# Layer-norm scaling of the first chunk moved to the Vector engine, with per-group semaphores for the scale copy and the normalised result

A Trainium2 kernel in raw Bass, reviewed for correctness before it was run.

## The reference

~~~python
import numpy as np
import jax
import jax.numpy as jnp
def _softmax(x, axis=-1):
    return jax.nn.softmax(x, axis=axis)
def _gelu(x):
    return jax.nn.gelu(x, approximate=True)
def _silu(x):
    return jax.nn.silu(x)
def _sigmoid(x):
    return jax.nn.sigmoid(x)
def _layernorm(x, axis=-1, eps=1e-05):
    m = jnp.mean(x, axis=axis, keepdims=True)
    v = jnp.var(x, axis=axis, keepdims=True)
    return (x - m) / jnp.sqrt(v + eps)
def _scatter_add(tgt, idx, src, axis=0):
    return tgt.at[idx].add(src)
def _segment_sum(src, seg, n):
    return jax.ops.segment_sum(src, seg, n)
kernel_name = 'mk_metaformer_d1_conv_nchw256_r4_a75307'
def setup_inputs(seed: int=0):
    np.random.seed(seed)
    _w = jnp.asarray
    def _rec_inputs():
        import jax
        import jax.numpy as jnp
        _gk = jax.random.key(seed)
        x = -0.0002091 + 1 * jax.random.normal(jax.random.fold_in(_gk, 1), (32, 64, 56, 56), jnp.float32)
        return x
    x = _rec_inputs()
    def _L0_conv_setup():
        import jax, jax.numpy as jnp
        import numpy as np
        K = 10.0
        T = 0.1
        BN_EPS = 1e-05
        @jax.custom_vjp
        def binary_quantize(x):
            return jnp.sign(x)
        def _bq_fwd(x):
            return (jnp.sign(x), x)
        def _bq_bwd(x, g):
            return (K * T * (1.0 - jnp.tanh(x * T) ** 2) * g,)
        binary_quantize.defvjp(_bq_fwd, _bq_bwd)
        def _convalg(x, weight, gamma, beta):
            co = weight.shape[0]
            wf = weight.reshape(co, -1)
            bw = weight - wf.mean(-1).reshape(co, 1, 1, 1)
            std = jnp.std(bw.reshape(co, -1), axis=-1, ddof=1).reshape(co, 1, 1, 1)
            bw = bw / std
            sw = jax.lax.stop_gradient(2.0 ** jnp.round(jnp.log2(jnp.abs(bw).reshape(co, -1).mean(-1)))).reshape(co, 1, 1, 1)
            bwq = binary_quantize(bw) * sw
            ba = binary_quantize(x)
            y = jax.lax.conv_general_dilated(ba, bwq, window_strides=(1, 1), padding=((1, 1), (1, 1)), dimension_numbers=('NCHW', 'OIHW', 'NCHW'))
            mean = y.mean(axis=(0, 2, 3), keepdims=True)
            var = y.var(axis=(0, 2, 3), keepdims=True)
            yn = (y - mean) * jax.lax.rsqrt(var + BN_EPS)
            yn = yn * gamma.reshape(1, -1, 1, 1) + beta.reshape(1, -1, 1, 1)
            return jnp.clip(yn, -1.0, 1.0)
        key = jax.random.key(seed)
        k1, k2 = jax.random.split(key, 2)
        return {'x': jax.random.normal(k1, (32, 64, 56, 56), dtype=jnp.float32), 'weight': jax.random.normal(k2, (64, 64, 3, 3), dtype=jnp.float32) * 0.05, 'gamma': jnp.ones((64,), dtype=jnp.float32), 'beta': jnp.zeros((64,), dtype=jnp.float32)}
    _L0_conv_all = _L0_conv_setup()
    _L0_conv_in = {k: v for k, v in _L0_conv_all.items() if k in ('weight', 'gamma', 'beta')}
    del _L0_conv_all
    def _L0_ffn_setup():
        import jax, jax.numpy as jnp
        import numpy as np
        BN_EPS = 0.001
        def _bn(h, g, b, m, v):
            return g * (h - m) * jax.lax.rsqrt(v + BN_EPS) + b
        key = jax.random.key(seed)
        ks = jax.random.split(key, 8)
        B, F, Df = (64, 16, 64)
        E, H, D = (8, 64, 64)
        s1 = 1.0 / np.sqrt(Df)
        s2 = 1.0 / np.sqrt(H)
        return {'x': jax.random.normal(ks[0], (B, F, Df), jnp.float32), 'Wr': jax.random.normal(ks[1], (Df, E), jnp.float32) * s1, 'br': jnp.zeros((E,), jnp.float32), 'W1': jax.random.normal(ks[2], (E, Df, H), jnp.float32) * s1, 'b1': jnp.zeros((E, H), jnp.float32), 'g1': jnp.ones((E, H), jnp.float32), 'be1': jnp.zeros((E, H), jnp.float32), 'm1': jnp.zeros((E, H), jnp.float32), 'v1': jnp.ones((E, H), jnp.float32), 'W2': jax.random.normal(ks[3], (E, H, H), jnp.float32) * s2, 'b2': jnp.zeros((E, H), jnp.float32), 'g2': jnp.ones((E, H), jnp.float32), 'be2': jnp.zeros((E, H), jnp.float32), 'm2': jnp.zeros((E, H), jnp.float32), 'v2': jnp.ones((E, H), jnp.float32), 'Wo': jax.random.normal(ks[4], (E, H, D), jnp.float32) * s2, 'bo': jnp.zeros((E, D), jnp.float32)}
    _L0_ffn_all = _L0_ffn_setup()
    _L0_ffn_in = {k: v for k, v in _L0_ffn_all.items() if k in ('Wr', 'br', 'W1', 'b1', 'g1', 'be1', 'm1', 'v1', 'W2', 'b2', 'g2', 'be2', 'm2', 'v2', 'Wo', 'bo')}
    del _L0_ffn_all
    return {'x': x, 'L0_conv_weight': _L0_conv_in['weight'], 'L0_conv_gamma': _L0_conv_in['gamma'], 'L0_conv_beta': _L0_conv_in['beta'], 'L0_ffn_Wr': _L0_ffn_in['Wr'], 'L0_ffn_br': _L0_ffn_in['br'], 'L0_ffn_W1': _L0_ffn_in['W1'], 'L0_ffn_b1': _L0_ffn_in['b1'], 'L0_ffn_g1': _L0_ffn_in['g1'], 'L0_ffn_be1': _L0_ffn_in['be1'], 'L0_ffn_m1': _L0_ffn_in['m1'], 'L0_ffn_v1': _L0_ffn_in['v1'], 'L0_ffn_W2': _L0_ffn_in['W2'], 'L0_ffn_b2': _L0_ffn_in['b2'], 'L0_ffn_g2': _L0_ffn_in['g2'], 'L0_ffn_be2': _L0_ffn_in['be2'], 'L0_ffn_m2': _L0_ffn_in['m2'], 'L0_ffn_v2': _L0_ffn_in['v2'], 'L0_ffn_Wo': _L0_ffn_in['Wo'], 'L0_ffn_bo': _L0_ffn_in['bo']}
def reference(x, L0_conv_weight, L0_conv_gamma, L0_conv_beta, L0_ffn_Wr, L0_ffn_br, L0_ffn_W1, L0_ffn_b1, L0_ffn_g1, L0_ffn_be1, L0_ffn_m1, L0_ffn_v1, L0_ffn_W2, L0_ffn_b2, L0_ffn_g2, L0_ffn_be2, L0_ffn_m2, L0_ffn_v2, L0_ffn_Wo, L0_ffn_bo):
    import jax
    import jax.numpy as jnp
    def _L0_conv_ref(x, weight, gamma, beta):
        import jax, jax.numpy as jnp
        import numpy as np
        K = 10.0
        T = 0.1
        BN_EPS = 1e-05
        @jax.custom_vjp
        def binary_quantize(x):
            return jnp.sign(x)
        def _bq_fwd(x):
            return (jnp.sign(x), x)
        def _bq_bwd(x, g):
            return (K * T * (1.0 - jnp.tanh(x * T) ** 2) * g,)
        binary_quantize.defvjp(_bq_fwd, _bq_bwd)
        def _convalg(x, weight, gamma, beta):
            co = weight.shape[0]
            wf = weight.reshape(co, -1)
            bw = weight - wf.mean(-1).reshape(co, 1, 1, 1)
            std = jnp.std(bw.reshape(co, -1), axis=-1, ddof=1).reshape(co, 1, 1, 1)
            bw = bw / std
            sw = jax.lax.stop_gradient(2.0 ** jnp.round(jnp.log2(jnp.abs(bw).reshape(co, -1).mean(-1)))).reshape(co, 1, 1, 1)
            bwq = binary_quantize(bw) * sw
            ba = binary_quantize(x)
            y = jax.lax.conv_general_dilated(ba, bwq, window_strides=(1, 1), padding=((1, 1), (1, 1)), dimension_numbers=('NCHW', 'OIHW', 'NCHW'))
            mean = y.mean(axis=(0, 2, 3), keepdims=True)
            var = y.var(axis=(0, 2, 3), keepdims=True)
            yn = (y - mean) * jax.lax.rsqrt(var + BN_EPS)
            yn = yn * gamma.reshape(1, -1, 1, 1) + beta.reshape(1, -1, 1, 1)
            return jnp.clip(yn, -1.0, 1.0)
        return _convalg(x, weight, gamma, beta)
    def _L0_ffn_ref(x, Wr, br, W1, b1, g1, be1, m1, v1, W2, b2, g2, be2, m2, v2, Wo, bo):
        import jax, jax.numpy as jnp
        import numpy as np
        BN_EPS = 0.001
        def _bn(h, g, b, m, v):
            return g * (h - m) * jax.lax.rsqrt(v + BN_EPS) + b
        feat = jnp.mean(x, axis=0)
        w = jax.nn.softmax(feat @ Wr + br, axis=-1)
        h = jnp.einsum('bfd,edh->bfeh', x, W1) + b1
        h = jax.nn.relu(_bn(h, g1, be1, m1, v1))
        h = jnp.einsum('bfeh,ehk->bfek', h, W2) + b2
        h = jax.nn.relu(_bn(h, g2, be2, m2, v2))
        y = jnp.einsum('bfeh,ehd->bfed', h, Wo) + bo
        return jnp.einsum('bfed,fe->bfd', y, w)
    def _gn(v, G=32, eps=1e-05):
        B_, C_, H_, W_ = v.shape
        g = v.reshape(B_, G, C_ // G, H_, W_)
        m = jnp.mean(g, axis=(2, 3, 4), keepdims=True)
        s = jnp.var(g, axis=(2, 3, 4), keepdims=True)
        return ((g - m) / jnp.sqrt(s + eps)).reshape(v.shape)
    def _ln_c(v, eps=1e-06):
        m = jnp.mean(v, axis=1, keepdims=True)
        s = jnp.var(v, axis=1, keepdims=True)
        return (v - m) / jnp.sqrt(s + eps)
    def _ln_t(v, eps=1e-05):
        m = jnp.mean(v, axis=-1, keepdims=True)
        s = jnp.var(v, axis=-1, keepdims=True)
        return (v - m) / jnp.sqrt(s + eps)
    def _to_tokens(v):
        B_, C_, H_, W_ = v.shape
        return v.reshape(B_, C_, H_ * W_).transpose(0, 2, 1)
    def _from_tokens(t, like):
        B_, C_, H_, W_ = like.shape
        return t.transpose(0, 2, 1).reshape(B_, C_, H_, W_)
    x = x + _L0_conv_ref(_ln_c(x), L0_conv_weight, L0_conv_gamma, L0_conv_beta)
    t = _to_tokens(x)
    t = t + _L0_ffn_ref(_ln_t(t), L0_ffn_Wr, L0_ffn_br, L0_ffn_W1, L0_ffn_b1, L0_ffn_g1, L0_ffn_be1, L0_ffn_m1, L0_ffn_v1, L0_ffn_W2, L0_ffn_b2, L0_ffn_g2, L0_ffn_be2, L0_ffn_m2, L0_ffn_v2, L0_ffn_Wo, L0_ffn_bo)
    x = _from_tokens(t, x)
    return x
_drawn_inputs = setup_inputs
def setup_inputs(seed=0):
    import zlib
    import numpy as np
    out = dict(_drawn_inputs(seed))
    spreads = {'L0_conv_gamma': (1.0, 0.2),
     'L0_conv_beta': (0.0, 0.1),
     'L0_ffn_br': (0.0, 0.329),
     'L0_ffn_b1': (0.0, 0.52),
     'L0_ffn_g1': (1.0, 0.2),
     'L0_ffn_be1': (0.0, 0.501),
     'L0_ffn_m1': (0.0, 0.542),
     'L0_ffn_v1': (1.0, 0.6),
     'L0_ffn_b2': (0.0, 0.38),
     'L0_ffn_g2': (1.0, 0.2),
     'L0_ffn_be2': (0.0, 0.42),
     'L0_ffn_m2': (0.0, 0.359),
     'L0_ffn_v2': (1.0, 0.6),
     'L0_ffn_bo': (0.0, 0.1)}
    factors = {}
    for name, (base, spread) in spreads.items():
        noise = np.random.default_rng([zlib.crc32(name.encode()), seed]).standard_normal(out[name].shape)
        drawn = base * np.exp(spread * noise) if base else spread * noise
        out[name] = jnp.asarray(drawn.astype(out[name].dtype))
    for name, factor in factors.items():
        out[name] = (out[name] * factor).astype(out[name].dtype)
    return out
~~~

## The kernel before

This version passed the check below.

Parts that the change does not touch are left out, as marked.

~~~python
from contextlib import ExitStack
import concourse.bass as bass
from concourse import mybir
F32 = mybir.dt.float32
F32R = mybir.dt.float32r
F16 = mybir.dt.float16
BF16 = mybir.dt.bfloat16
I32 = mybir.dt.int32
ALU = mybir.AluOpType
ACT = mybir.ActivationFunctionType
AX = mybir.AxisListType
P = 128
B, C, H, W = 32, 64, 56, 56
E = 8
PAIRS = E // 2
RP = H // 2
SLOTS = RP + 1
TAPS = 9
GA = 4
KG = RP // GA
XRING = 4
G = 4
BG = B // G
NG = BG * W
UNITS = G * PAIRS
LN_EPS, BN1_EPS, BNF_EPS = 1e-5, 1e-5, 1e-3
SHIFT = 0.125
EXP_MASK = 0x7F800000
SQRT2 = 2.0 ** 0.5
class Schedule:
    def __init__(self, t, split, low_by_vector, centre, var, inv, spread, norm, feat, stack, logits, exp, gate, wb, const):
        self.t, self.split, self.low_by_vector, self.centre = t, split, low_by_vector, centre
        self.var, self.inv, self.spread, self.norm, self.feat = var, inv, spread, norm, feat
        self.stack, self.logits, self.exp, self.gate, self.wb, self.const = stack, logits, exp, gate, wb, const
def slot_group(i):
    return (0 if i == 0 else KG * i + 1), KG * (i + 1) + 1
def metaformer_kernel(nc, x, cw, gamma, beta, Wr, br, W1, b1, g1, be1, m1, v1, W2, b2, g2, be2, m2, v2, Wo, bo, out):
    with ExitStack() as ctx:
        def sb(name, shape, dt, to=ctx):
            return to.enter_context(nc.sbuf_tensor(name, shape, dt))
        def sem(name):
            return ctx.enter_context(nc.semaphore(name))
        XIN_OVER = -(-B // SLOTS)
        y = sb("y", [P, RP, B, W], F16)
        ident = sb("ident", [P, P], F32)
        ones64 = sb("ones64", [P, P], F32)
        centre = sb("centre", [P, P], F32R)
        var_ones = sb("var_ones", [P, 32], F32)
        spread = sb("spread", [P, P], F32R)
        halves = sb("halves", [P, P], F32)
        convw = sb("convw", [P, 3, 2, P], BF16)
# ... lines 52 to 62 left out
        SCALE, OFFSET, SW = bn[:, 0:1], bn[:, 1:2], bn[:, 2:3]
# ... lines 64 to 106 left out
        ps = ctx.enter_context(nc.psum_tensor("ps", [P, 8, 512], F32))
# ... lines 108 to 131 left out
        clip_done = sem("clip_done")
        x1_done = sem("x1_done")
        ph_done = sem("ph_done")
        pl_done = [sem(f"pl_done{g}") for g in range(G)]
        centre_done = sem("centre_done")
        xc_done = sem("xc_done")
        var_done = sem("var_done")
        root_steps = sem("root_steps")
        root_done = sem("root_done")
        rs_done = sem("rs_done")
        d_rs = sem("d_rs")
        rb_full = sem("rb_full")
        rb_done = sem("rb_done")
        u_done = sem("u_done")
        shi_done = sem("shi_done")
        slo_done = sem("slo_done")
        feat_done = sem("feat_done")
        logits_done = sem("logits_done")
        gate_sub = sem("gate_sub")
        gate_exp = sem("gate_exp")
        gate_done = sem("gate_done")
        wb_full = sem("wb_full")
        wb_done = sem("wb_done")
        g_full = sem("g_full")
        g_done = sem("g_done")
        x1g_done = sem("x1g_done")
# ... lines 158 to 168 left out
        stored = [[sem(f"stored{i}_{g}") for g in range(G)] for i in range(2)]
        RING2, RINGA, RINGS = 2, GA, 2 * GA
        x_pairs = x.rearrange("b c (k two) w -> b c k two w", two=2)
        N_CW, N_W2, N_FFN = 4, 4, 21
        FOLD_VAR = 4
        FOLD_TMP = 23
        FOLD_ALL = 36
        FOLD_DVE = 7
        DVE_SPREAD = 12
        HALVES = 2 * UNITS
        STEADY = Schedule(
            t=(1, 3, 7, 9),
            split=(3, 5, 9, 11),
            low_by_vector=(),
            centre=(5, 7, 11, 13),
            var=15,
            inv=17,
            spread=(20, 21, 22, 23),
            norm=(21, 21, 23, 23),
            feat=(23, 23, 25, 25),
            stack=(25, 29, 35, 39),
            logits=27, exp=28, gate=29, wb=31, const=33)
        AHEAD = Schedule(t=(0, 0, 0, 0), split=(1, 2, 3, 4), low_by_vector=(0, 1, 2, 3), centre=(2, 3, 4, 5), var=6, inv=7,
                         spread=(8, 9, 10, 11), norm=(8, 9, 10, 11), feat=(9, 10, 11, 12), stack=(12, 15, 35, 39),
                         logits=13, exp=13, gate=14, wb=15, const=33)
        LAST_AHEAD = 15
        AT_CONST = (2, 3, 8, 9)
        def groups_at(when, h):
            return [g for g in range(G) if when[g] == h]
        def x1_low(ops, eng, q, s, g):
            eng.wait_ge(ph_done, G * q + g + 1)
            ops.tensor_tensor(pl[:, g % 2, :], o[:, s, BG * g:BG * g + BG, :].rearrange("p b w -> p (b w)"),
                              ph[:, g % 2, :].bitcast(F32), ALU.subtract).then_inc(pl_done[g], 1)
        def body_of_chunks(eng, chunk):
            chunk(0, 0, 0, True, False)
            with eng.Fori(0, RP // 2 - 1) as j:
# ... lines 205 to 207 left out
        def prep_half(prep, k, s, j, last, half):
            if not last:
                prep(STEADY, k + 1, 1 - s, j + s, half)
            prep(STEADY, k, s, j, half + HALVES)
# ... lines 212 to 218 left out
        with nc.Block() as block:
            @block.sync
            def _(sp):
# ... lines 222 to 242 left out
                load_chunk(0)
                sp.wait_ge(x1_done, G + RING2)
                load_chunk(1)
                def store(k, s, g):
                    images = slice(BG * g, BG * g + BG)
                    oq = out[images, :, bass.ds(2 * k, 2), :] if not isinstance(k, int) else out[images, :, 2 * k:2 * k + 2, :]
                    sp.wait_ge(out_done, G * k + g + 2)
                    for h in range(2):
                        sp.dma_start(oq[:, :, h, :].rearrange("b c w -> c b w"),
                                     o[64 * h:64 * h + 64, s, images]).then_inc(stored[s][g], 16)
                def chunk(k, s, loads):
                    store(k, s, 0)
                    if loads:
                        sp.wait_ge(x1_done, G * k + 2 * G + RING2)
                        load_chunk(k + 2)
                    for g in range(1, G):
                        store(k, s, g)
                with sp.Fori(0, RP // 2 - 1) as j:
                    for s in range(2):
                        chunk(2 * j + s, s, True)
                chunk(RP - 2, 0, False)
                chunk(RP - 1, 1, False)
                for s in stored[0] + stored[1]:
                    sp.wait_ge(s, 32 * (RP // 2) + 16)
            @block.gpsimd
            def _(pool):
                for s, n in ((x1_done, RING2), (u_done, G)):
                    pool.sem_inc(s, n)
                nc.gpsimd.memset(ident[:], 0.0).then_inc(s_const, 1)
                nc.gpsimd.memset(halves[:], 0.0).then_inc(s_const, 1)
                nc.gpsimd.memset(ones64[:], 0.0)
                nc.gpsimd.memset(var_ones[:], 0.0)
                nc.gpsimd.memset(tmp[:, 0:P], 0.0).then_inc(s_const, 1)
                pool.wait_ge(s_const, 3)
                nc.gpsimd.affine_select(out=ident[:], in_=ident[:], compare_op=ALU.not_equal, fill=1.0, base=0,
                                        pattern=[[-1, P]], channel_multiplier=1).then_inc(s_const, 1)
                for n, base in enumerate((0, C, -C)):
                    pool.wait_ge(s_const, 4 + n)
                    nc.gpsimd.affine_select(out=halves[:], in_=halves[:], compare_op=ALU.not_equal, fill=0.5, base=base,
                                            pattern=[[-1, P]], channel_multiplier=1).then_inc(s_const, 1)
                for h in range(2):
                    pool.wait_ge(s_const, 7 + h)
                    nc.gpsimd.memset(ones64[64 * h:64 * h + 64, 64 * h:64 * h + 64], 1.0 / C).then_inc(s_const, 1)
                for h in range(2):
                    pool.wait_ge(s_const, 9 + h)
                    nc.gpsimd.memset(var_ones[64 * h:64 * h + 64, h:h + 1], 1.0 / C).then_inc(s_const, 1)
                for g in range(G):
                    pool.wait_ge(s_const, 11 + g)
                    nc.gpsimd.affine_select(out=tmp[:, 0:P].rearrange("p (h m) -> p h m", h=2), in_=tmp[:, 0:P].rearrange("p (h m) -> p h m", h=2),
                                            compare_op=ALU.not_equal, fill=-0.5, base=-32 * g,
                                            pattern=[[-1, 2], [0, C]], channel_multiplier=1).then_inc(s_const, 1)
                dma = pool.dma_start
                for i, vec in enumerate((g1, v1, b1, m1, be1, g2, v2)):
                    dma(rows[:, i, :], vec.rearrange("(o e) h -> o (e h)", o=1).broadcast_to([P, E * C])).then_inc(s_ffn, 16)
# ... lines 297 to 303 left out
                for h in range(2):
                    dma(brb[:, h, :], br.rearrange("(o e) -> o e", o=1).broadcast_to([W, E])).then_inc(s_ffn, 16)
                pool.wait_ge(s_zero, 2)
                for h in range(2):
                    dma(wr[64 * h:64 * h + 64, h, :], Wr).then_inc(s_ffn, 16)
# ... lines 309 to 311 left out
                T = nc.gpsimd
                count = [0]
                def step(ins):
                    count[0] += 1
                    ins.then_inc(f_pool, 1)
                    pool.wait_ge(f_pool, count[0])
                def inverse_root(var, first):
                    step(T.tensor_tensor(var, var, first, ALU.mult))
                    step(T.tensor_tensor(var, var, first, ALU.mult))
# ... lines 321 to 323 left out
                c1 = lambda i: cols[:, i, :]
                pool.wait_ge(s_ffn, 16 * N_FFN)
                pool.wait_ge(s_dve, DVE_SPREAD)
                step(T.tensor_scalar(r1(1), r1(1), BNF_EPS, None, ALU.add))
                step(T.tensor_scalar(r1(6), r1(6), BNF_EPS, None, ALU.add))
# ... lines 329 to 331 left out
                step(T.tensor_scalar(wr[:], wr[:], 1.0 / B, None, ALU.mult))
                pool.wait_ge(f_act, 6)
                inverse_root(r1(1), r1(3))
                inverse_root(c1(1), c1(5))
                inverse_root(r1(6), tmp[:])
                step(T.tensor_tensor(r1(6), tmp[:], r1(5), ALU.mult))
                step(T.tensor_tensor(c1(1), c1(5), c1(0), ALU.mult))
                step(T.tensor_tensor(r1(1), r1(3), r1(0), ALU.mult))
                step(T.tensor_tensor(r1(2), r1(2), r1(1), ALU.mult))
                step(T.tensor_tensor(tmp[:], wraw[:].rearrange("p e h -> p (e h)"), r1(1), ALU.mult))
                step(T.tensor_tensor(r1(2), r1(2), r1(4), ALU.add))
                step(T.tensor_tensor(c1(2), c1(2), c1(1), ALU.mult))
                step(T.tensor_tensor(bias2[:], c1(2), c1(4), ALU.add))
                step(T.tensor_scalar(negb2[:], bias2[:], -1.0, None, ALU.mult))
                for q in range(PAIRS):
                    for h in range(2):
                        half = slice(64 * h, 64 * h + 64)
                        step(T.tensor_copy(c2sel[half, q, 2 * q + h:2 * q + h + 1], bias2[half, q:q + 1]))
                w2f = w2raw[:].rearrange("p q m -> p (q m)")
                pool.wait_ge(s_w2, 16 * N_W2)
                step(T.tensor_tensor(w2f, w2f, r1(6), ALU.mult))
                def x1(q, s, j, g):
                    if g == 0:
                        pool.wait_ge(x_loaded, 32 * q + 32)
                    pool.wait_ge(stored[s][g], 32 * j + 16)
                    pool.wait_ge(clip_done, G * q + g + 1)
                    og = o[:, s, BG * g:BG * g + BG, :]
                    nc.gpsimd.tensor_tensor(og, xin[:, BG * g:BG * g + BG, :],
                                            t[:, g].rearrange("p (b w) -> p b w", w=W), ALU.add).then_inc(x1_done, 1)
                def norm(q, g):
                    pool.wait_ge(rb_done, G * q + g + 1)
                    nc.gpsimd.tensor_tensor(xc[:, g], xc[:, g], t[:, g], ALU.mult).then_inc(u_done, 1)
                def add_const(k, s, g):
                    if g == 0:
                        pool.wait_ge(g_done, k + 2)
                    og = o[:, s, BG * g:BG * g + BG, :]
                    nc.gpsimd.tensor_tensor(og, og, gconst[:, s:s + 1, :].broadcast_to([P, BG, W]), ALU.add).then_inc(x1g_done, 1)
                def prep(at, q, s, j, h):
                    for g in groups_at(at.split, h):
                        if g not in at.low_by_vector:
                            x1_low(nc.gpsimd, pool, q, s, g)
                    for g in groups_at(at.t, h):
                        x1(q, s, j, g)
                    for g in groups_at(at.norm, h):
                        norm(q, g)
                def chunk(k, s, j, first, last):
                    for n in range(UNITS):
                        unit = UNITS * k + n
                        prep_half(prep, k, s, j, last, 2 * n)
                        if n == 0:
                            pool.wait_ge(wb_done, k + 1)
                        pool.wait_ge(relu1_done, unit + 2)
                        nc.gpsimd.tensor_tensor(v[:, n % 2, 1].rearrange("p (b w) -> p b w", w=W),
                                                v[:, n % 2, 1].rearrange("p (b w) -> p b w", w=W),
                                                wb[:, s, n % PAIRS, 1:2, :].broadcast_to([P, BG, W]),
                                                ALU.mult).then_inc(v1_done, 1)
                        for g in groups_at(AT_CONST, n):
                            add_const(k, s, g)
                        prep_half(prep, k, s, j, last, 2 * n + 1)
                for h in range(LAST_AHEAD + 1):
                    prep(AHEAD, 0, 0, 0, h)
                body_of_chunks(pool, chunk)
            @block.tensor
            def _(pe):
                for s, n in ((a_conv, RINGS), (centre_done, RING2), (z2_full[0], RING2), (z2_full[1], RING2), (l3_done, RING2)):
                    pe.sem_inc(s, n)
                mm = nc.tensor.matmul
                pe.wait_ge(s_act, 2)
# ... lines 400 to 404 left out
                def centre_image(b, i):
                    pe.wait_ge(a_split, b + 1)
                    for g in range(GA):
# ... lines 408 to 410 left out
                        mm(at, centre[:], xhi[:, i % 2, lo:hi, :], start=True, stop=False)
                        mm(at, centre[:], xlo[:, i % 2, lo:hi, :], start=False, stop=True).then_inc(a_centred, 1)
                def conv_image(b, i):
                    for g in range(GA):
# ... lines 415 to 434 left out
                def layer1(k, n):
# ... lines 436 to 438 left out
                    for par in range(2):
                        pe.wait_ge(hlo_done[par], unit + 1)
                        at = ps[:, 2 * (n % 2) + par, 0:NG]
                        mm(at, w1hi[:, P * q:P * q + P], stack[:, par, g, :], start=True, stop=False)
                        mm(at, w1lo[:, P * q:P * q + P], stack[:, par, g, :], start=False, stop=True).then_inc(z1_full[par], 1)
                def layer2(k, n):
                    unit, q = UNITS * k + n, n % PAIRS
                    for par in range(2):
                        pe.wait_ge(hlo_done[par], unit + 1 + RING2)
                        pe.wait_ge((v0_done, relu1_done)[par], unit + 1)
                        at = ps[:, 4 + par, 0:NG]
# ... lines 450 to 462 left out
                def prep(at, q, s, j, h):
                    for g in groups_at(at.centre, h):
                        pe.wait_ge(pl_done[g], q + 1)
                        pe.wait_ge(xc_done, G * q + g + 1)
                        if g == 0:
                            pe.wait_ge(g_done, q + 1)
                        mm(misc[:, 0:NG], centre[:], ph[:, g % 2, :], start=True, stop=False)
                        mm(misc[:, 0:NG], centre[:], pl[:, g % 2, :], start=False, stop=True).then_inc(centre_done, 1)
                    if h == at.var:
                        pe.wait_ge(xc_done, G * q + G + 1)
                        for g in range(G):
                            last = mm(misc[32 * g:32 * g + 32, 0:NG], var_ones[:], t[:, g, :], start=True, stop=True)
                        last.then_inc(var_done, 1)
                    for g in groups_at(at.spread, h):
                        if g == 0:
                            pe.wait_ge(rs_done, q + 1)
                        else:
                            pe.wait_ge(rb_done, G * q + g)
                        r = slice(32 * g, 32 * g + 32)
                        mm(misc[:, 0:NG], spread[r, :], rhi[r, :], start=True, stop=False)
                        mm(misc[:, 0:NG], spread[r, :], rlo[r, :], start=False, stop=True).then_inc(rb_full, 1)
                    if h == at.logits:
                        pe.wait_ge(feat_done, q + 1)
                        pe.wait_ge(rb_done, G * q + G)
                        mm(misc[0:W, 0:2 * E], feat[:], wr[:].rearrange("p a e -> p (a e)"), start=True, stop=True).then_inc(logits_done, 1)
                    if h == at.wb:
                        pe.wait_ge(gate_done, q + 1)
                        for pair in range(PAIRS):
                            for par in range(2):
                                col = (2 * pair + par) * W
                                for half in range(2):
                                    e = 2 * pair + half
                                    mm(misc[64 * half:64 * half + 64, col:col + W], gate_w[:, par, e:e + 1].broadcast_to([P, C]),
                                       ident[:, 0:W], start=True, stop=True)
                        mm(misc[0:2 * E, NG:NG + W], gate_w[:].rearrange("p a e -> p (a e)"), ident[:, 0:W],
                           start=True, stop=True).then_inc(wb_full, 1)
                    if h == at.const:
                        pe.wait_ge(wb_done, q + 1)
                        mm(misc[:, 0:W], expert_const[:], wT[:], start=True, stop=True).then_inc(g_full, 1)
                def chunk(k, s, j, first, last):
                    for n in range(UNITS):
                        if n + 1 < UNITS:
                            layer1(k, n + 1)
                        elif not last:
                            layer1(k + 1, 0)
                        prep_half(prep, k, s, j, last, 2 * n)
                        layer2(k, n)
                        prep_half(prep, k, s, j, last, 2 * n + 1)
                        if n:
                            layer3(k, n - 1)
                        elif not first:
                            layer3(k - 1, UNITS - 1)
                    if last:
                        layer3(k, UNITS - 1)
                for h in range(AHEAD.logits):
                    prep(AHEAD, 0, 0, 0, h)
                pe.wait_ge(f_pool, FOLD_ALL)
                for q in range(PAIRS):
                    last = mm(ps[0:2 * E, 3, 0:C], c2sel[:, q, :], wo[:, q, :], start=(q == 0), stop=(q == PAIRS - 1))
                last.then_inc(s_pe, 1)
                pe.wait_ge(f_dve, FOLD_DVE)
                for h in range(AHEAD.logits, LAST_AHEAD + 1):
                    if h == AHEAD.wb:
                        layer1(0, 0)
                    prep(AHEAD, 0, 0, 0, h)
                body_of_chunks(pe, chunk)
            @block.scalar
            def _(act):
                for s, n in ((a_signed, RINGA), (a_kept, RINGA), (relu1_done, 1), (xc_done, 1), (g_done, 1)):
                    act.sem_inc(s, n)
                A = nc.scalar.activation
                act.wait_ge(s_dve, 6)
                A(bn[:, 8:9], bn[:, 7:8], ACT.Sqrt, scale=1.0 / (C * TAPS - 1)).then_inc(s_act, 1)
                A(cwsign[:, :, 1:4, :], cwt[0:64].rearrange("p ci ky kx -> p kx ky ci"), ACT.Sign).then_inc(s_act, 1)
                act.preload_act_table_set("natural_log_exp_and_others")
                act.wait_ge(s_pe, 1)
                A(convw[:, 0:2].rearrange("p k a m -> p (k a m)"), ps[:, 0, :], ACT.Copy)
                A(convw[:, 2].rearrange("p a m -> p (a m)"), ps[:, 1, 0:256], ACT.Copy).then_inc(s_act, 1)
                def sign_image(b, i):
                    act.wait_ge(a_conv, GA * b + GA)
                    for g in range(GA):
                        lo, hi = slot_group(g)
                        act.wait_ge(a_centred, GA * b + g + 1)
                        A(sgn[:, i % 2, lo:hi, 1:W + 1], ps[:, g, 0:(hi - lo) * W].rearrange("p (k w) -> p k w", w=W),
                          ACT.Sign).then_inc(a_signed, 1)
                def keep_image(b):
                    for g in range(GA):
                        act.wait_ge(a_conv, GA * b + g + 1 + RINGS)
                        yb = y[:, KG * g:KG * g + KG, b, :] if isinstance(b, int) else \
                            y[:, KG * g:KG * g + KG, bass.ds(b, 1), :].rearrange("p k o w -> p (k o) w")
                        A(yb, ps[:, GA + g, 0:KG * W].rearrange("p (k w) -> p k w", w=W), ACT.Copy).then_inc(a_kept, 1)
                act.wait_ge(s_zero, 2)
                sign_image(0, 0)
                def image(b, i, r, left):
                    if not isinstance(b, int) or left:
                        sign_image(b + 1, i + 1)
                    keep_image(b)
                def fold_roots():
                    act.wait_ge(f_pool, FOLD_VAR)
                    count = 0
                    for var, first in ((rows[:, 1, :], rows[:, 3, :]), (cols[:, 1, :], cols[:, 5, :]), (rows[:, 6, :], tmp[:])):
                        A(first, var, ACT.Ln).then_inc(f_act, 1)
                        act.wait_ge(f_act, count + 1)
                        A(first, first, ACT.Exp, scale=-0.5).then_inc(f_act, 1)
# ... lines 567 to 578 left out
                def relu1(k, n):
                    unit = UNITS * k + n
                    act.wait_ge(z2_full[1], unit + 1 + RING2)
                    act.wait_ge(l3_done, unit + 1)
                    A(v[:, n % 2, 1, :], ps[:, 5, 0:NG], ACT.Relu, bias=bias2[:, n % PAIRS:n % PAIRS + 1]).then_inc(relu1_done, 1)
                def prep(at, q, s, j, h):
                    for g in groups_at(at.split, h):
                        act.wait_ge(x1_done, G * q + g + 1 + RING2)
                        act.wait_ge(centre_done, G * q + g + 1)
                        A(ph[:, g % 2, :], o[:, s, BG * g:BG * g + BG, :].rearrange("p b w -> p (b w)"), ACT.Copy).then_inc(ph_done, 1)
                    for g in groups_at(at.centre, h):
                        act.wait_ge(centre_done, G * q + g + 1 + RING2)
                        act.wait_ge(slo_done, G * q + g + 1)
                        A(t[:, g], misc[:, 0:NG], ACT.Square)
                        A(xc[:, g, :], misc[:, 0:NG], ACT.Copy).then_inc(xc_done, 1)
                    for g in groups_at(at.t, h):
                        act.wait_ge(u_done, G * q + g + 1)
                        yq = y[:, q, BG * g:BG * g + BG, :] if isinstance(q, int) else \
                            y[:, bass.ds(q, 1), BG * g:BG * g + BG, :].rearrange("p o b w -> p (o b) w")
                        A(t[:, g].rearrange("p (b w) -> p b w", w=W), yq, ACT.Identity, bias=OFFSET, scale=SCALE).then_inc(t_done, 1)
                    if h == at.var:
                        act.wait_ge(var_done, q + 1)
                        A(rs[:], misc[:, 0:NG], ACT.Ln, bias=LN_EPS).then_inc(root_steps, 1)
                        act.wait_ge(root_steps, 2 * q + 1)
                        A(rs[:], rs[:], ACT.Exp, scale=-0.5).then_inc(root_steps, 1)
                        act.wait_ge(root_steps, 2 * q + 2)
                        A(sq[:], rs[:], ACT.Square).then_inc(root_done, 1)
                    for g in groups_at(at.spread, h):
                        act.wait_ge(rb_full, G * q + g + 1)
                        A(t[:, g], misc[:, 0:NG], ACT.Copy).then_inc(rb_done, 1)
                    for g in groups_at(at.stack, h):
                        act.wait_ge(u_done, G * q + g + 1 + G)
                        for par in range(2):
                            half = slice(64 * par, 64 * par + 64)
                            A(stack[half, par, g, :], xc[half, g, :], ACT.Copy, bias=SHIFT).then_inc(shi_done, 1)
                    if h == at.exp:
                        act.wait_ge(gate_sub, q + 1)
                        A(gate_e[:], gate[:], ACT.Exp).then_inc(gate_exp, 1)
                    if h == at.wb:
                        act.wait_ge(wb_full, q + 1)
                        A(wT[:], misc[0:2 * E, NG:NG + W], ACT.Copy)
                        A(wb[:, s].rearrange("p a b w -> p (a b w)"), misc[:, 0:NG], ACT.Copy).then_inc(wb_done, 1)
                    if h == at.const:
                        act.wait_ge(g_full, q + 1)
                        A(gconst[:, s, :], misc[:, 0:W], ACT.Copy).then_inc(g_done, 1)
                def chunk(k, s, j, first, last):
                    for n in range(UNITS):
                        if n + 1 < UNITS:
                            relu_hi(k, n + 1)
                        elif not last:
                            relu_hi(k + 1, 0)
                        prep_half(prep, k, s, j, last, 2 * n)
# ... lines 631 to 633 left out
                for h in range(LAST_AHEAD + 1):
                    prep(AHEAD, 0, 0, 0, h)
                relu_hi(0, 0)
                body_of_chunks(act, chunk)
            @block.vector
            def _(dve):
                V = nc.vector
# ... lines 641 to 666 left out
                def fold_parts():
# ... lines 668 to 681 left out
                    then(V.tensor_tensor(w2l, w2f, w2h.bitcast(F32), ALU.subtract))
                def split(b, i, r):
                    s4 = i % XRING
                    dve.wait_ge(s_xa[s4], 32 * (r + i // XRING) + 32)
# ... lines 686 to 724 left out
                V.scalar_tensor_tensor(out=bn[:, 5:6], in0=bn[:, 14:15], scalar=bn[:, 14:15], in1=bn[:, 5:6],
                                       op0=ALU.mult, op1=ALU.add).then_inc(a_stats, 1)
                dve.wait_ge(s_pe, 3)
                V.tensor_scalar(bn[:, 13:14], ps[:, 0, 1:2], SW, None, ALU.mult).then_inc(d_bn, 1)
                dve.wait_ge(d_bn, 1)
                V.tensor_scalar(bn[:, 10:11], var, SW, BN1_EPS, ALU.mult, ALU.add).then_inc(a_stats, 1)
                dve.wait_ge(s_act, 4)
                V.reciprocal(bn[:, 15:16], bn[:, 11:12]).then_inc(d_bn, 1)
                dve.wait_ge(d_bn, 2)
                V.tensor_scalar(bn[:, 14:15], bn[:, 15:16], SW, None, ALU.mult).then_inc(d_bn, 1)
                dve.wait_ge(d_bn, 3)
                V.tensor_scalar(SCALE, bn[:, 14:15], gb[:, 0:1], None, ALU.mult).then_inc(d_bn, 1)
                dve.wait_ge(d_bn, 4)
                V.tensor_scalar(bn[:, 14:15], mean, SCALE, None, ALU.mult).then_inc(d_bn, 1)
                dve.wait_ge(d_bn, 5)
                V.tensor_tensor(OFFSET, gb[:, 1:2], bn[:, 14:15], ALU.subtract).then_inc(s_bn, 1)
# ... lines 741 to 744 left out
                def v0(k, s, n):
                    unit, q = UNITS * k + n, n % PAIRS
                    if n == 0:
                        dve.wait_ge(wb_done, k + 1)
                    dve.wait_ge(z2_full[0], unit + 1 + RING2)
                    dve.wait_ge(l3_done, unit + 1)
                    V.scalar_tensor_tensor(out=v[:, n % 2, 0, :].rearrange("p (b w) -> p b w", w=W),
                                           in0=ps[:, 4, 0:NG].rearrange("p (b w) -> p b w", w=W), scalar=negb2[:, q:q + 1],
                                           in1=wb[:, s, q, 0:1, :].broadcast_to([P, BG, W]),
                                           op0=ALU.max, op1=ALU.mult).then_inc(v0_done, 1)
                def add_out(k, s, g):
                    dve.wait_ge(l3_done, UNITS * k + PAIRS * g + PAIRS + RING2)
                    dve.wait_ge(x1g_done, G * k + g + 1)
                    og = o[:, s, BG * g:BG * g + BG, :].rearrange("p b w -> p (b w)")
                    V.tensor_tensor(og, ps[:, 6, 0:NG], og, ALU.add).then_inc(out_done, 1)
                GATE_STEPS, RS_STEPS = 4, 3
                def prep(at, q, s, j, h):
                    for g in groups_at(at.t, h):
                        dve.wait_ge(t_done, G * q + g + 1)
                        V.tensor_scalar(t[:, g, :], t[:, g, :], 1.0, -1.0, ALU.min, ALU.max).then_inc(clip_done, 1)
                    for g in groups_at(at.split, h):
                        if g in at.low_by_vector:
                            x1_low(V, dve, q, s, g)
                    if h == at.inv:
                        dve.wait_ge(root_done, q + 1)
                        V.scalar_tensor_tensor(out=sq[:], in0=misc[:, 0:NG], scalar=LN_EPS, in1=sq[:],
                                               op0=ALU.add, op1=ALU.mult).then_inc(d_rs, 1)
                        dve.wait_ge(d_rs, RS_STEPS * q + 1)
                        V.scalar_tensor_tensor(out=rs[:], in0=sq[:], scalar=-3.0, in1=rs[:],
                                               op0=ALU.add, op1=ALU.mult).then_inc(d_rs, 1)
                        dve.wait_ge(d_rs, RS_STEPS * q + 2)
                        V.tensor_copy(rhi[:], rs[:]).then_inc(d_rs, 1)
                        dve.wait_ge(d_rs, RS_STEPS * q + 3)
                        V.tensor_tensor(rlo[:], rs[:], rhi[:].bitcast(F32), ALU.subtract).then_inc(rs_done, 1)
                    for g in groups_at(at.feat, h):
                        dve.wait_ge(u_done, G * q + g + 1 + G)
                        V.tensor_reduce(feat4[:, g, :], xc[:, g, :].rearrange("p (b w) -> p w b", w=W), AX.X, ALU.add).then_inc(d_feat, 1)
                        if g == G - 1:
                            dve.wait_ge(d_feat, G * q + G)
                            V.tensor_reduce(feat[:], feat4[:].rearrange("p g w -> p w g"), AX.X, ALU.add).then_inc(feat_done, 1)
                    for g in groups_at(at.stack, h):
                        for par in range(2):
                            half = slice(64 * par, 64 * par + 64)
                            other = slice(64 - 64 * par, 128 - 64 * par)
                            dve.wait_ge(shi_done, 2 * (G * q + g) + par + 1)
                            last = V.scalar_tensor_tensor(out=stack[other, par, g, :], in0=xc[half, g, :], scalar=SHIFT,
                                                          in1=stack[half, par, g, :].bitcast(F32), op0=ALU.add, op1=ALU.subtract)
                        last.then_inc(slo_done, 1)
                    if h == at.logits:
                        dve.wait_ge(logits_done, q + 1)
                        V.tensor_tensor(gate[:].rearrange("p a e -> p (a e)"), misc[0:W, 0:2 * E], brb[:].rearrange("p a e -> p (a e)"), ALU.add).then_inc(d_gate, 1)
                        dve.wait_ge(d_gate, GATE_STEPS * q + 1)
                        V.tensor_reduce(gate_s[:, :, 0:1], gate[:], AX.X, ALU.max).then_inc(d_gate, 1)
                        dve.wait_ge(d_gate, GATE_STEPS * q + 2)
                        V.tensor_tensor(gate[:], gate[:], gate_s[:, :, 0:1].broadcast_to([W, 2, E]), ALU.subtract).then_inc(gate_sub, 1)
                    if h == at.gate:
                        dve.wait_ge(gate_exp, q + 1)
                        V.tensor_reduce(gate_s[:, :, 0:1], gate_e[:], AX.X, ALU.add).then_inc(d_gate, 1)
                        dve.wait_ge(d_gate, GATE_STEPS * q + 3)
                        V.reciprocal(gate_s[:, :, 1:2], gate_s[:, :, 0:1]).then_inc(d_gate, 1)
                        dve.wait_ge(d_gate, GATE_STEPS * q + 4)
                        V.tensor_tensor(gate_w[0:W], gate_e[:], gate_s[:, :, 1:2].broadcast_to([W, 2, E]), ALU.mult).then_inc(gate_done, 1)
                def chunk(k, s, j, first, last):
                    for n in range(UNITS):
# ... lines 809 to 835 left out
_INS = ["x", "L0_conv_weight", "L0_conv_gamma", "L0_conv_beta", "L0_ffn_Wr", "L0_ffn_br", "L0_ffn_W1", "L0_ffn_b1",
        "L0_ffn_g1", "L0_ffn_be1", "L0_ffn_m1", "L0_ffn_v1", "L0_ffn_W2", "L0_ffn_b2", "L0_ffn_g2", "L0_ffn_be2",
        "L0_ffn_m2", "L0_ffn_v2", "L0_ffn_Wo", "L0_ffn_bo"]
def kernel(**inputs):
# ... lines 840 to 844 left out
    for name in _INS:
        a = _np.ascontiguousarray(inputs[name])
        arrays[f"in_{name}"] = a
        args.append(nc.dram_tensor(f"in_{name}", a.shape, mybir.dt.from_np(a.dtype), kind="ExternalInput").ap())
    args.append(nc.dram_tensor("out", (B, C, H, W), F32, kind="ExternalOutput").ap())
# ... lines 850 to 853 left out
~~~

## The change

Before the main loop starts, the first chunk is prepared on the `AHEAD` schedule, where the path PE spread, Scalar copy into `t`, GpSimd multiply into `xc` is pure latency. The change lets the Vector engine multiply `xc` directly by the spread scale in PSUM for the groups listed in `norm_by_vector`, which skips the copy and the slower GpSimd multiply. Steady-state chunks keep the Scalar copy and the GpSimd multiply. `rb_done` and `u_done` become one semaphore per group, so that the count for each group stays well defined whichever engine does the step.

~~~diff
--- before.py
+++ after.py
@@ -27,11 +27,13 @@
 SHIFT = 0.125
 EXP_MASK = 0x7F800000
 SQRT2 = 2.0 ** 0.5
 class Schedule:
-    def __init__(self, t, split, low_by_vector, centre, var, inv, spread, norm, feat, stack, logits, exp, gate, wb, const):
+    def __init__(self, t, split, low_by_vector, centre, var, inv, spread, norm, norm_by_vector, feat, stack,
+                 logits, exp, gate, wb, const):
         self.t, self.split, self.low_by_vector, self.centre = t, split, low_by_vector, centre
-        self.var, self.inv, self.spread, self.norm, self.feat = var, inv, spread, norm, feat
+        self.var, self.inv, self.spread, self.norm = var, inv, spread, norm
+        self.norm_by_vector, self.feat = norm_by_vector, feat
         self.stack, self.logits, self.exp, self.gate, self.wb, self.const = stack, logits, exp, gate, wb, const
 def slot_group(i):
     return (0 if i == 0 else KG * i + 1), KG * (i + 1) + 1
 def metaformer_kernel(nc, x, cw, gamma, beta, Wr, br, W1, b1, g1, be1, m1, v1, W2, b2, g2, be2, m2, v2, Wo, bo, out):
@@ -140,10 +142,10 @@
         root_done = sem("root_done")
         rs_done = sem("rs_done")
         d_rs = sem("d_rs")
         rb_full = sem("rb_full")
-        rb_done = sem("rb_done")
-        u_done = sem("u_done")
+        rb_done = [sem(f"rb_done{g}") for g in range(G)]
+        u_done = [sem(f"u_done{g}") for g in range(G)]
         shi_done = sem("shi_done")
         slo_done = sem("slo_done")
         feat_done = sem("feat_done")
         logits_done = sem("logits_done")
@@ -184,13 +186,15 @@
             var=15,
             inv=17,
             spread=(20, 21, 22, 23),
             norm=(21, 21, 23, 23),
+            norm_by_vector=(),
             feat=(23, 23, 25, 25),
             stack=(25, 29, 35, 39),
             logits=27, exp=28, gate=29, wb=31, const=33)
         AHEAD = Schedule(t=(0, 0, 0, 0), split=(1, 2, 3, 4), low_by_vector=(0, 1, 2, 3), centre=(2, 3, 4, 5), var=6, inv=7,
-                         spread=(8, 9, 10, 11), norm=(8, 9, 10, 11), feat=(9, 10, 11, 12), stack=(12, 15, 35, 39),
+                         spread=(8, 9, 10, 11), norm=(8, 9, 10, 11),
+                         norm_by_vector=(0, 1, 2, 3), feat=(9, 10, 11, 12), stack=(12, 15, 35, 39),
                          logits=13, exp=13, gate=14, wb=15, const=33)
         LAST_AHEAD = 15
         AT_CONST = (2, 3, 8, 9)
         def groups_at(when, h):
@@ -265,9 +269,9 @@
                 for s in stored[0] + stored[1]:
                     sp.wait_ge(s, 32 * (RP // 2) + 16)
             @block.gpsimd
             def _(pool):
-                for s, n in ((x1_done, RING2), (u_done, G)):
+                for s, n in ((x1_done, RING2), *((u, 1) for u in u_done)):
                     pool.sem_inc(s, n)
                 nc.gpsimd.memset(ident[:], 0.0).then_inc(s_const, 1)
                 nc.gpsimd.memset(halves[:], 0.0).then_inc(s_const, 1)
                 nc.gpsimd.memset(ones64[:], 0.0)
@@ -358,10 +362,10 @@
                     og = o[:, s, BG * g:BG * g + BG, :]
                     nc.gpsimd.tensor_tensor(og, xin[:, BG * g:BG * g + BG, :],
                                             t[:, g].rearrange("p (b w) -> p b w", w=W), ALU.add).then_inc(x1_done, 1)
                 def norm(q, g):
-                    pool.wait_ge(rb_done, G * q + g + 1)
-                    nc.gpsimd.tensor_tensor(xc[:, g], xc[:, g], t[:, g], ALU.mult).then_inc(u_done, 1)
+                    pool.wait_ge(rb_done[g], q + 1)
+                    nc.gpsimd.tensor_tensor(xc[:, g], xc[:, g], t[:, g], ALU.mult).then_inc(u_done[g], 1)
                 def add_const(k, s, g):
                     if g == 0:
                         pool.wait_ge(g_done, k + 2)
                     og = o[:, s, BG * g:BG * g + BG, :]
@@ -372,9 +376,10 @@
                             x1_low(nc.gpsimd, pool, q, s, g)
                     for g in groups_at(at.t, h):
                         x1(q, s, j, g)
                     for g in groups_at(at.norm, h):
-                        norm(q, g)
+                        if g not in at.norm_by_vector:
+                            norm(q, g)
                 def chunk(k, s, j, first, last):
                     for n in range(UNITS):
                         unit = UNITS * k + n
                         prep_half(prep, k, s, j, last, 2 * n)
@@ -475,16 +480,21 @@
                         last.then_inc(var_done, 1)
                     for g in groups_at(at.spread, h):
                         if g == 0:
                             pe.wait_ge(rs_done, q + 1)
+                        elif g - 1 in at.norm_by_vector:
+                            pe.wait_ge(u_done[g - 1], q + 2)
                         else:
-                            pe.wait_ge(rb_done, G * q + g)
+                            pe.wait_ge(rb_done[g - 1], q + 1)
                         r = slice(32 * g, 32 * g + 32)
                         mm(misc[:, 0:NG], spread[r, :], rhi[r, :], start=True, stop=False)
                         mm(misc[:, 0:NG], spread[r, :], rlo[r, :], start=False, stop=True).then_inc(rb_full, 1)
                     if h == at.logits:
                         pe.wait_ge(feat_done, q + 1)
-                        pe.wait_ge(rb_done, G * q + G)
+                        if G - 1 in at.norm_by_vector:
+                            pe.wait_ge(u_done[G - 1], q + 2)
+                        else:
+                            pe.wait_ge(rb_done[G - 1], q + 1)
                         mm(misc[0:W, 0:2 * E], feat[:], wr[:].rearrange("p a e -> p (a e)"), start=True, stop=True).then_inc(logits_done, 1)
                     if h == at.wb:
                         pe.wait_ge(gate_done, q + 1)
                         for pair in range(PAIRS):
@@ -529,8 +539,10 @@
             @block.scalar
             def _(act):
                 for s, n in ((a_signed, RINGA), (a_kept, RINGA), (relu1_done, 1), (xc_done, 1), (g_done, 1)):
                     act.sem_inc(s, n)
+                for g in AHEAD.norm_by_vector:
+                    act.sem_inc(rb_done[g], 1)
                 A = nc.scalar.activation
                 act.wait_ge(s_dve, 6)
                 A(bn[:, 8:9], bn[:, 7:8], ACT.Sqrt, scale=1.0 / (C * TAPS - 1)).then_inc(s_act, 1)
                 A(cwsign[:, :, 1:4, :], cwt[0:64].rearrange("p ci ky kx -> p kx ky ci"), ACT.Sign).then_inc(s_act, 1)
@@ -591,9 +603,9 @@
                         act.wait_ge(slo_done, G * q + g + 1)
                         A(t[:, g], misc[:, 0:NG], ACT.Square)
                         A(xc[:, g, :], misc[:, 0:NG], ACT.Copy).then_inc(xc_done, 1)
                     for g in groups_at(at.t, h):
-                        act.wait_ge(u_done, G * q + g + 1)
+                        act.wait_ge(u_done[g], q + 1)
                         yq = y[:, q, BG * g:BG * g + BG, :] if isinstance(q, int) else \
                             y[:, bass.ds(q, 1), BG * g:BG * g + BG, :].rearrange("p o b w -> p (o b) w")
                         A(t[:, g].rearrange("p (b w) -> p b w", w=W), yq, ACT.Identity, bias=OFFSET, scale=SCALE).then_inc(t_done, 1)
                     if h == at.var:
@@ -603,12 +615,13 @@
                         A(rs[:], rs[:], ACT.Exp, scale=-0.5).then_inc(root_steps, 1)
                         act.wait_ge(root_steps, 2 * q + 2)
                         A(sq[:], rs[:], ACT.Square).then_inc(root_done, 1)
                     for g in groups_at(at.spread, h):
-                        act.wait_ge(rb_full, G * q + g + 1)
-                        A(t[:, g], misc[:, 0:NG], ACT.Copy).then_inc(rb_done, 1)
+                        if g not in at.norm_by_vector:
+                            act.wait_ge(rb_full, G * q + g + 1)
+                            A(t[:, g], misc[:, 0:NG], ACT.Copy).then_inc(rb_done[g], 1)
                     for g in groups_at(at.stack, h):
-                        act.wait_ge(u_done, G * q + g + 1 + G)
+                        act.wait_ge(u_done[g], q + 2)
                         for par in range(2):
                             half = slice(64 * par, 64 * par + 64)
                             A(stack[half, par, g, :], xc[half, g, :], ACT.Copy, bias=SHIFT).then_inc(shi_done, 1)
                     if h == at.exp:
@@ -775,10 +788,14 @@
                         dve.wait_ge(d_rs, RS_STEPS * q + 2)
                         V.tensor_copy(rhi[:], rs[:]).then_inc(d_rs, 1)
                         dve.wait_ge(d_rs, RS_STEPS * q + 3)
                         V.tensor_tensor(rlo[:], rs[:], rhi[:].bitcast(F32), ALU.subtract).then_inc(rs_done, 1)
+                    for g in groups_at(at.spread, h):
+                        if g in at.norm_by_vector:
+                            dve.wait_ge(rb_full, G * q + g + 1)
+                            V.tensor_tensor(xc[:, g], xc[:, g], misc[:, 0:NG], ALU.mult).then_inc(u_done[g], 1)
                     for g in groups_at(at.feat, h):
-                        dve.wait_ge(u_done, G * q + g + 1 + G)
+                        dve.wait_ge(u_done[g], q + 2)
                         V.tensor_reduce(feat4[:, g, :], xc[:, g, :].rearrange("p (b w) -> p w b", w=W), AX.X, ALU.add).then_inc(d_feat, 1)
                         if g == G - 1:
                             dve.wait_ge(d_feat, G * q + G)
                             V.tensor_reduce(feat[:], feat4[:].rearrange("p g w -> p w g"), AX.X, ALU.add).then_inc(feat_done, 1)
~~~

## The check

The check is the build for the chip, then a run in the instruction-level simulator with its race detector on. The run must end, and the outputs must be finite and agree with the reference within bounds. The ways it can end:

A. it passes
B. a data race: two accesses to the same memory (SBUF, PSUM or DRAM) that nothing orders, a PSUM bank conflict among them
C. a semaphore race: a wait that different increments can meet, or an increment or clear that is not ordered with a wait and can change what the wait sees
D. deadlock or hang: instructions wait on each other for ever, whether the build finds the cycle, the simulator stops, or the run times out
E. NaN or inf turns up in an output or on the way
F. wrong values: finite, but they differ from the reference by more than the check allows
G. a read of memory that was never written or still holds another tile's data, or an access out of bounds
H. the build refuses the kernel: no space, an operand or instruction that the hardware rules do not allow, or a check of the builder such as low-precision accumulation
I. the chip stops the program with an error

## The review, before the run

**`u_done[g]`: three sources of increments.** GpSimd adds 1 at the start. Vector adds 1 for q=0 (`.then_inc(u_done[g], 1)` after `rb_full`). GpSimd adds 1 per q≥1.
- The old wait `G * q + g + 1` with a start of G meant "norm(q-1, g) done". The new `q + 1` with a start of 1 means the same.
- The old `G * q + g + 1 + G` meant "norm(q, g) done", and `q + 2` means that.
- At q=0, `t` waits for 1, while stack, feat and PE wait for 2. At q=1, `t` waits for 2.

Can different increments meet one wait?
- Scalar's `act.wait_ge(u_done[g], q + 1)` at h=0 sees GpSimd's initial increment. `t_done` then carries that to Vector, so Vector's increment follows the initial one.
- GpSimd's q=1 increment needs `rb_done[g]` ≥ 2. That comes after Scalar's `t` step for q=1, which waited for 2, so it follows Vector's increment.
- The late q=0 stack waits (groups 2 and 3 at 35 and 39, halves 3 and 7 of chunk 0) precede Scalar's q=1 spread at 20 to 23. No count of 3 can overtake them.
- `pl_done[g]` already had this shape, Vector in `AHEAD` and GpSimd later, and passed.

**`rb_done[g]`.** Only Scalar increments it: 1 at the start in place of the skipped q=0 copy, then 1 per q≥1. GpSimd and PE wait for `q + 1`, which is 2 at q=1. The start covers groups 0 to 3, exactly those skipped.

**`rb_full`.** PE alone increments it, four per q. Vector waits for 1 to 4 at q=0, and Scalar waits from 5 at q=1.

**PSUM `misc`.** Spread g is written by PE and read by Vector after `rb_full`. PE overwrites it only after `pe.wait_ge(u_done[g - 1], q + 2)`. Logits waits on `u_done[G - 1]` as well as `feat_done`. Before spread 0, `rs_done` orders Vector's own read in `inv` and, through `root_done`, Scalar's `Ln` read. Scalar does not touch the bank between h=6 and h=15, so there is no bank conflict.

**`xc`.** Scalar's centre copies reach Vector through `xc_done`, `var_done`, `root_done` and `rs_done`. Readers are feat (Vector waits on its own `u_done[g]`, so the same-engine read is fenced) and stack (Scalar waits for 2). The q=1 overwrite still waits on `slo_done`, which follows both.

**`t`.** It no longer receives the scale at q=0, and nothing reads that copy. Its last q=0 reader is PE's variance matmul, and Scalar already waited on `var_done` before it rewrites `t`. GpSimd's x1 read is ordered before Scalar's Square by `x1_done`.

**Deadlock.**
- In `AHEAD`, Vector runs inv at 7 and norms at 8 to 11. PE's spread g needs norm g-1, which Vector issues one step earlier.
- Feat g comes one step after norm g. At h=12 Scalar's stack waits on `u_done[0]`, already met, and then Vector gets `shi_done`.
- GpSimd, left with only x1 in `AHEAD`, stops at `wb_done` in chunk 0 and is ordered after the prologue there.

**Operands and numerics.** The Vector multiply has one SBUF input and one PSUM input; the Trainium skill's "PSUM — Partial Sum Buffer" allows at most one tensor input from PSUM. Both inputs and the output start at partition 0 and cover 448 columns, within one bank. The product uses the same scale the copy carried, so the values should match. Six more semaphores should fit, judging by the visible declarations.

**Least trust.** The omitted Vector prologue deserves the least trust. PE's spreads now depend on Vector at h=8 to 11. If Vector waited there for the `c2sel` product, which PE issues only after h=12, the two would block each other. PE's split at `AHEAD.logits` suggests Vector waits after h=12. An omitted use of the old `u_done` or `rb_done` would also break, but every visible use is converted.

Chances: A 88%, B 3%, C 3%, D 3%, E 0.5%, F 1%, G 0.5%, H 1%, I 0%.

Forecast: A.

## The result

The version passed the check.

## An earlier try

An earlier version of this change deadlocked:

~~~text
DeadlockException: Deadlock detected!
simulate(): machine quiescent with 20 timeline(s) still parked — deadlock:
  core 0 I-1661: parked on DeviceAcquire { device: Engine { engine: PE, component: WAIT_STAGE }, role: OTHER, parts: DeviceParts { mask: 65535, mode: 0 } }
  core 0 I-1661: parked on SemWait { wait: SyncWait { sync_type: semaphore, id: 141, ant_name: Some("rb_done0"), wait_mode: sem_ge_imm, wait_value: Some(2), wait_reg: None }, receive_overhead_ns: 29 }
  core 0 I-1662: parked on DeviceAcquire { device: Engine { engine: PE, component: WAIT_STAGE }, role: OTHER, parts: DeviceParts { mask: 65535, mode: 0 } }
  core 0 I-1664: parked on DeviceAcquire { device: Engine { engine: PE, component: WAIT_STAGE }, role: OTHER, parts: DeviceParts { mask: 65535, mode: 0 } }
  core 0 I-3607: parked on SemWait { wait: SyncWait { sync_type: semaphore, id: 140, ant_name: Some("rb_full"), wait_mode: sem_ge_imm, wait_value: Some(6), wait_reg: None }, receive_overhead_ns: 8 }
  core 0 I-3609: parked on DeviceAcquire { device: Engine { engine: Activation, component: WAIT_STAGE }, role: OTHER, parts: DeviceParts { mask: 65535, mode: 0 } }
[cut]
~~~

From that version to this one:

~~~diff
--- before.py
+++ after.py
@@ -534,18 +534,20 @@
                 for h in range(AHEAD.logits, LAST_AHEAD + 1):
                     if h == AHEAD.wb:
                         layer1(0, 0)
                     prep(AHEAD, 0, 0, 0, h)
                 body_of_chunks(pe, chunk)
             @block.scalar
             def _(act):
                 for s, n in ((a_signed, RINGA), (a_kept, RINGA), (relu1_done, 1), (xc_done, 1), (g_done, 1)):
                     act.sem_inc(s, n)
+                for g in AHEAD.norm_by_vector:
+                    act.sem_inc(rb_done[g], 1)
                 A = nc.scalar.activation
                 act.wait_ge(s_dve, 6)
                 A(bn[:, 8:9], bn[:, 7:8], ACT.Sqrt, scale=1.0 / (C * TAPS - 1)).then_inc(s_act, 1)
                 A(cwsign[:, :, 1:4, :], cwt[0:64].rearrange("p ci ky kx -> p kx ky ci"), ACT.Sign).then_inc(s_act, 1)
                 act.preload_act_table_set("natural_log_exp_and_others")
                 act.wait_ge(s_pe, 1)
                 A(convw[:, 0:2].rearrange("p k a m -> p (k a m)"), ps[:, 0, :], ACT.Copy)
                 A(convw[:, 2].rearrange("p a m -> p (a m)"), ps[:, 1, 0:256], ACT.Copy).then_inc(s_act, 1)
                 def sign_image(b, i):
~~~

## Why

**The start count on `rb_done` decides whether it runs.** Without the two lines `for g in AHEAD.norm_by_vector:` and `act.sem_inc(rb_done[g], 1)`, the earlier try deadlocked. With them the version passed, and the last diff shows no other difference.

The counts explain it. At q=0 Scalar skips its copy for all four groups, so `rb_done[g]` gets no increment there. PE and GpSimd still ask for `q + 1` from q=1 on. In the earlier try, Scalar's q=1 copy brought `rb_done[0]` only to 1.

In code order for q=1, Scalar copies group 0 at half 20 and comes to group 1 at half 21. PE issues spread 0 at half 20. At half 21, before spread 1, it reaches `pe.wait_ge(rb_done[g - 1], q + 1)`, which asks `rb_done0` for 2.

The tool shows exactly these waits:
- I-1661 is parked on `rb_done0` with value 2. In PE's code that is spread 1 of q=1.
- I-3607 is parked on `rb_full` with value 6, which is 4·1 + 1 + 1, Scalar's wait for group 1 of q=1.

Scalar waits for a matmul that PE issues only after its own wait. The next increment of `rb_done[0]` is Scalar's copy for q=2, which lies behind Scalar's wait. The start count makes the q=1 copy the second increment, so PE goes on.

**PSUM `misc` at q=0.** The start count also means that `rb_done[g]` is 1 before any spread has run. It therefore cannot guard the bank at q=0. The guard is `pe.wait_ge(u_done[g - 1], q + 2)`, which needs Vector's multiply of the previous group. Had the spread branch kept `rb_done[g - 1], q + 1`, PE could have overwritten the scale while Vector read it (not run). The matching branch at `at.logits` matters less: `feat_done` already follows every `feat` step, and each of those follows its group's multiply.

**`u_done[g]`.** GpSimd adds 1 at the start, Vector adds 1 at q=0, and GpSimd adds 1 for each later q. The consumers in `feat` and `stack` ask for `q + 2`, and the rewrite of `t` asks for `q + 1`. Vector's increment follows the start count, since Scalar's `act.wait_ge(u_done[g], q + 1)` comes before `t_done`, which Vector waits on. Leaving out the start count would park Scalar at h=0 (not run).

**`xc`.** Scalar's centre copies reach Vector through `xc_done`, PE's variance matmul, `root_done` and Vector's own `rs_done` step. Vector's in-place multiply is fenced from its own reduction by `dve.wait_ge(u_done[g], q + 2)`. Scalar's stack copy waits for the same count. The q=1 overwrite waits on `slo_done`.

**Producer and consumer use the same list.** Scalar copies a group only under `if g not in at.norm_by_vector`, and Vector multiplies under the opposite test. `rb_full` therefore keeps one waiter per group, with PE adding four per q.

**The operand rule.** The new multiply takes `xc` from SBUF and `misc` from PSUM. That keeps to the limit of one PSUM tensor input that the review cites.

**Not settled.** The initial counts of `slo_done` and the order of Vector's prologue lie in lines left out; only the pass speaks for them. No timing is shown, so a gain in latency is not shown either.

## On a chip

The pass does not show the kernel on silicon, where real engine timing applies and the Trainium skill's "PSUM — Partial Sum Buffer" says that two engines on one bank and quadrant at once give an error status and wrong data. The code keeps PE and Vector apart on `misc` by semaphores on completed instructions, not by timing. Speed and accuracy on a chip are shown by nothing here.

## The review in hindsight

The forecast was right. The deciding step was the count for `rb_done[g]`: "1 at the start in place of the skipped q=0 copy, then 1 per q≥1", set against waits of 2 at q=1. The earlier try deadlocked when that start count was missing.

The gap is in what was spelled out. The review put least trust in the omitted Vector prologue, which could not be read, and gave the start count two short sentences. It did not say what happens without it, although the visible lines suffice: Scalar skips four increments while PE and GpSimd still wait for `q + 1`.

It also did not say that the same start count makes `rb_done` useless as a guard at q=0, so that PE's switch to `u_done[g - 1], q + 2` is required. It did quote that wait as what protects the bank.

## What to carry to other kernels

When a step is skipped on one schedule only, list every increment it made and every later wait that counts from the start of the run. Supply the missing increments or lower those waits: here the version without the four start counts deadlocked while the next chunk was being prepared. Then check that a semaphore raised in advance is not also the guard of a buffer during the skipped trips. The Trainium skill's "PSUM — Partial Sum Buffer" asks that PSUM be guarded by bank and quadrant, so whatever releases the bank must follow the completed read of the engine that now reads it.
